# A change to a kernel

A Trainium2 kernel in raw Bass. Each change is traced through the code before it is run; then its result is given, and at the end why.

## The inputs

From the reference program:

~~~python
kernel_name = 'mk_lm_tower_d1_tok_ids256_r4_2f75c2'
~~~

The reference program's inputs, by name, type and shape:

~~~text
x: int32 [2, 1024]
L0_tok_emb_byte: float32 [64, 64]
L0_tok_hash_tables: float32 [4, 1024, 64]
L0_tok_Wq: float32 [64, 64]
L0_tok_bq: float32 [64]
L0_tok_conv_w: float32 [64, 1, 4]
L0_tok_conv_b: float32 [64]
L0_tok_Win: float32 [132, 128]
L0_tok_b_in: float32 [128]
L0_tok_Wg: float32 [128, 32]
L0_tok_bg: float32 [32]
L0_tok_Wi: float32 [128, 32]
L0_tok_bi: float32 [32]
L0_tok_Wo: float32 [32, 128]
L0_tok_bo: float32 [128]
L0_tok_ln_g: float32 [128]
L0_tok_ln_b: float32 [128]
L0_tok_mlp_w: float32 [3, 128, 128]
L0_tok_mlp_b: float32 [3, 128]
L0_tok_Wout: float32 [128, 64]
L0_tok_bout: float32 [64]
L0_attn_ln_gamma: float32 [64]
L0_attn_ln_beta: float32 [64]
L0_attn_Wq: float32 [64, 64]
L0_attn_bq: float32 [64]
L0_attn_Wk: float32 [64, 64]
L0_attn_bk: float32 [64]
L0_attn_Wv: float32 [64, 64]
L0_attn_bv: float32 [64]
L0_attn_Wpos: float32 [64, 64]
L0_attn_bpos: float32 [64]
L0_attn_Wo: float32 [64, 64]
L0_attn_bo: float32 [64]
L0_attn_u_bias: float32 [1, 4, 1, 16]
L0_attn_v_bias: float32 [1, 4, 1, 16]
L0_ffn_Wr: float32 [64, 8]
L0_ffn_br: float32 [8]
L0_ffn_W1: float32 [8, 64, 64]
L0_ffn_b1: float32 [8, 64]
L0_ffn_g1: float32 [8, 64]
L0_ffn_be1: float32 [8, 64]
L0_ffn_m1: float32 [8, 64]
L0_ffn_v1: float32 [8, 64]
L0_ffn_W2: float32 [8, 64, 64]
L0_ffn_b2: float32 [8, 64]
L0_ffn_g2: float32 [8, 64]
L0_ffn_be2: float32 [8, 64]
L0_ffn_m2: float32 [8, 64]
L0_ffn_v2: float32 [8, 64]
L0_ffn_Wo: float32 [8, 64, 64]
L0_ffn_bo: float32 [8, 64]
~~~

## The kernel

This version passes the check below. Parts that the changes do not touch are left out, as marked.

~~~python
from contextlib import ExitStack
import numpy as np
import concourse.bass as bass
from concourse import mybir
F32 = mybir.dt.float32
BF16 = mybir.dt.bfloat16
I32 = mybir.dt.int32
U32 = mybir.dt.uint32
ALU = mybir.AluOpType
ACT = mybir.ActivationFunctionType
AX = mybir.AxisListType
P = 128
B, T = 2, 1024
NT = T // P
NC = 2
CT = T // NC
TC = CT // P
V = 64
E = 64
H = 128
SS = 32
NW = 4
WINDOWS = (2, 4, 8, 16)
OFFSETS = (1, 2, 4, 8)
BASE, MOD = 257, 1024
KC = 4
SCH = 32
NQ = 4
QT = T // NQ
QG = QT // SCH
NL = 3
NH, HD = 4, 16
REL = 30
NR = 2 * REL + 1
HALF = 64
LPAD = HALF + 1
PW = 192
WIN = 192
EDGE = 32
NP6 = 96
NE, NPAIR = 8, 4
EPS_LN, EPS_BN = 1e-5, 1e-3
RING = 12
EXPERT_UNITS = tuple(b * NC + c for c in range(NC) for b in range(B))
LAG = 3
BEHIND = 2
QKG = ((0, 0), (0, 1), (1, 0), (0, 2), (2, 0), (1, 1))
UNITS = B * NC
STEPS = 16
PROLOGUE = (
    ("windows", 0, 0), ("hidden", 0, 0), ("windows", 0, 1), ("hidden", 0, 1), ("tail", 0, 0), ("tail", 0, 1),
    ("tail", 0, 2), ("windows", 1, 0), ("tail", 0, 3), ("hidden", 1, 0), ("windows", 1, 1), ("tail", 0, 4), ("tail", 0, 5),
    ("tail", 0, 6), ("hidden", 1, 1), ("tail", 0, 7), ("tail", 0, 8), ("setup", 0, 0), ("setup", 0, 1), ("tail", 1, 0),
    ("setup", 0, 2), ("setup", 0, 3), ("tail", 1, 1), ("setup", 0, 4), ("tail", 1, 2), ("setup", 0, 5), ("tail", 1, 3),
    ("setup", 0, 6), ("tail", 1, 4))
BESIDE = {k: (("tail", 1, 5 + k),) for k in range(4)} | {4 + k: (("setup", 1, k),) for k in range(7)} | {
    STEPS * UNITS + LAG + 10: (("norm", 0, 0),), STEPS * UNITS + LAG + 11: (("norm", 0, 1),),
    STEPS * UNITS + LAG + 13: (("norm", 0, 2),), STEPS * UNITS + LAG + 14: (("route", 0, 1),),
    STEPS * UNITS + LAG + 15: (("route", 0, 2),)}
EPILOGUE = (
    ("weigh", UNITS - 1, 6), ("route", 0, 3), ("weigh", UNITS - 1, 7), ("kept", UNITS - 1), ("finish", UNITS - 1, 0),
    ("finish", UNITS - 1, 1), ("pair", 0), ("finish", UNITS - 1, 2), ("pair", 1),
    ("finish", UNITS - 1, 3), ("finish", UNITS - 1, 4), ("norm", 1, 0), ("pair", 2), ("norm", 1, 1), ("pair", 3),
    ("pair", 4), ("norm", 1, 2), ("pair", 5), ("route", 1, 1), ("pair", 6), ("route", 1, 2), ("route", 1, 3),
    *(("pair", g) for g in range(7, 2 * B * NPAIR)))
FINISH = (4, 5, 6, 8, 9)
def order():
    steps = list(PROLOGUE)
    for t in range(STEPS * (UNITS + 1) + LAG):
        if t < STEPS * UNITS:
            steps.append(("maxima", *divmod(t, STEPS)))
        e = t - STEPS - LAG
        if e >= 0:
            steps.append(("exps", *divmod(e, STEPS)))
            u, k = divmod(e - 4, STEPS)
            if u >= 0 and k % 2 == 0:
                steps.append(("weigh", u, k // 2))
            u, k = divmod(e - STEPS, STEPS)
            if u >= 0 and k == 3:
                steps.append(("kept", u))
            if u >= 0 and k in FINISH:
                steps.append(("finish", u, FINISH.index(k)))
        u = (t + 1 - LAG) // STEPS - 1
        if t == STEPS * (u + 1) + LAG - 1 and 0 <= u < UNITS:
            steps.append(("rows", u))
        steps += BESIDE.get(t, ())
    return (*steps, *EPILOGUE)
def tower_bank(b):
    return 0 if b else 4
def max_bank(u):
    return 0 if u else 4
def f2_bank(g):
    return 2 if g < B * NPAIR or g % 2 else 6
def constants():
    power = [1]
    for _ in range(max(WINDOWS) - 1):
        power.append(power[-1] * BASE % MOD)
    band = np.zeros((P, 2, NW, P), np.float32)
    for k, w in enumerate(WINDOWS):
        for j in range(w):
            for t in range(P):
                src = t - j
                band[src % P, 0 if src >= 0 else 1, k, t] = power[j]
    n = np.arange(NR, dtype=np.float32)[:, None]
    div = np.exp(np.arange(0, E, 2, dtype=np.float32) * np.float32(-np.log(10000.0) / E)).astype(np.float32)
    ang = n * div
    enc = np.stack([np.sin(ang), np.cos(ang)], axis=-1).reshape(NR, E).astype(np.float32)
    heads = (np.arange(E)[:, None] // HD == np.arange(NH)[None, :]).astype(np.float32)
    start = (np.arange(QT) % SCH == 0).astype(np.float32)
    pair = (np.arange(NE)[:, None, None] == 2 * np.arange(NPAIR)[None, :, None] + np.arange(P)[None, None, :] // E)
    return {
        "band": band.reshape(P, -1),
        "ident": np.eye(P, dtype=np.float32),
        "encT": np.ascontiguousarray(enc.T),
        "heads": heads,
        "start": np.broadcast_to(start, (P, QT)).copy(),
        "pair": pair.astype(np.float32).reshape(NE, NPAIR * P),
        "iota": np.arange(P, dtype=np.float32)[:, None],
    }
PACK128 = (("mlp", NL * H), ("wg", SS), ("wi", SS), ("wout", E), ("wo4", H), ("fwo", NPAIR * E), ("start", QT))
PACK64 = (("winh", H), ("aqk", 2 * E), ("av", E), ("wpos", E), ("encT", NR), ("ao", E), ("wr", NE), ("w1", NE * E),
          ("heads", NH))
COLS = (("b_in", 1), ("ln_g", 1), ("ln_b", 1), ("mlp_b", NL), ("bg", 1), ("bi", 1), ("conv_b", 1), ("gamma", 1),
        ("beta", 1), ("bqk", 1), ("u", 1), ("v", 1), ("bpos", 1), ("bo", 1), ("convw", KC // 2), ("f1", 5 * NPAIR), ("f2", 5 * NPAIR))
ROWS = (("bq", E), ("bout", E), ("bv", E), ("ao_b", E), ("br", NE))
def spans(pack):
    at, out = 0, {}
    for name, n in pack:
        out[name] = (at, at + n)
        at += n
    return out, at
S128, N128 = spans(PACK128)
S64, N64 = spans(PACK64)
SCOL, NCOL = spans(COLS)
SROW, NROW = spans(ROWS)
def tower(nc, a):
    with ExitStack() as ctx:
        def sb(name, shape, dt=F32):
            return ctx.enter_context(nc.sbuf_tensor(name, shape, dt))
        made = {}
        def sem(name):
            if name not in made:
                made[name] = ctx.enter_context(nc.semaphore(name))
            return made[name]
        ps = ctx.enter_context(nc.psum_tensor("ps", [P, 8, 512], F32))
        bank = [ps[:, i, :] for i in range(8)]
# ... lines 147 to 149 left out
        iota, pair = sb("iota", [P, 1]), sb("pair", [P, NPAIR, P])
# ... lines 151 to 179 left out
        act_s = sb("act_s", [H, NC, CT])
        qsc, qbi, vbi, bgh = sb("qsc", [P, 1]), sb("qbi", [P, 1]), sb("vbi", [E, 1]), sb("bgh", [P, 1])
        htok = sb("htok", [P, B * NT, E])
# ... lines 183 to 186 left out
        lnT = sb("lnT", [P, B * T])[:]
        qk32 = act_s[:].rearrange("p c t -> p (c t)")
        hfTf = hfT[:].rearrange("p b t -> p (b t)")
        qv, wT = hfTf[:, 0:T], hfTf[:, T:2 * T]
# ... lines 191 to 195 left out
        pad = probf.rearrange("p (c n h w) -> p c n h w", c=NC, n=TC, h=NH)
        bias = sb("bias", [P, B, NT, NH, WIN])
        pend = sb("pend", [P, B, NT, NH, 2])
        mx = sb("mx", [P, B, NT, NH, 3])
        junk = sb("junk", [P, 2, WIN], BF16)
        tv = sb("tv", [P, 3, TC, NH])
        tr = sb("tr", [P, 3, TC, NH])
        tp = sb("tp", [P, 3, 3, TC, NH], BF16)
        identb = sb("identb", [P, P], BF16)
        den = sb("den", [P, TC, NH])
        xnf = xn[:].rearrange("p c n h -> p (c n h)")
        ctxn = xnf[:, 0:TC * E].rearrange("p (n e) -> p n e", e=E)
        rw = xnf[:, TC * E:TC * (E + NE)].rearrange("p (n e) -> p n e", e=NE)
        rwf = rw.rearrange("p n e -> p (n e)")
        w2bd = scan[:, 0:2, :].rearrange("p a (b t) -> p (a b) t", t=P)
        fsc, fbi = sb("fsc", [P, 2, NPAIR]), sb("fbi", [P, 2, NPAIR])
        bo8 = sb("bo8", [NE, E])
        rwm = sb("rwm", [P, TC])
        ff = bias[:, 0].rearrange("p n h w -> p (n h w)").rearrange("p (s t) -> p s t", t=CT)
        f1, f3 = ff[:, 0:2], ff[:, 4:4 + NPAIR]
        f2 = (ff[:, 2], ff[:, 3], act_s[:, 0, :], act_s[:, 1, :])
        wbc = (ff[:, 4 + NPAIR:4 + 2 * NPAIR], sb("wbc1", [P, NPAIR, CT])[:])
        spare = bias[:, 1].rearrange("p n h w -> p (n h w)").bitcast(I32)
        xrep, xsh = spare[0:V + NW, 0:B * T], spare[0:V + NW, B * T:2 * B * T]
        def c128(name):
            return w128[:, S128[name][0]:S128[name][1]]
        def c64(name, n=E):
            return w64[0:n, S64[name][0]:S64[name][1]]
        def col(name, i=0, n=P):
            return cols[0:n, SCOL[name][0] + i:SCOL[name][0] + i + 1]
        def row(name, *mid):
            r = rows[:, SROW[name][0]:SROW[name][1]]
            for k in mid:
                r = r.rearrange("p (o n) -> p o n", o=1).to_broadcast([P, k, r.shape[-1]])
            return r
        def padding(c, at, to, of):
            rows_ = pad[:, c].rearrange("p n h w -> p (n h) w")
            return rows_[:, :, at:to], rows_[:, :, of:of + 1].to_broadcast([P, TC * NH, to - at])
        skew = a["skew"]
        block = ctx.enter_context(nc.Block())
        @block.sync
        def _(sp):
            def load(name, dst, src):
                sp.dma_start(dst, src).then_inc(sem(name), 16)
# ... lines 240 to 257 left out
            for b in range(B):
# ... lines 259 to 262 left out
                def stack(parts):
                    for i in parts:
                        sp.wait_ge(sem(f"part_out{i}"), 16 * (b + 1))
                        for g, pair_ in enumerate(QKG):
                            for side, st in enumerate((qst, kst)):
                                if pair_[side] == i:
                                    load(f"stacked{b}", st[HD * g:HD * g + HD, b, :, :],
                                         a["parts"][b, i, side].rearrange("h d t -> d h t"))
                stack((0,))
                for c in range(NC):
# ... lines 273 to 281 left out
                    for g in range(2):
                        half = bias[HALF * g:HALF * g + HALF, b, ns].rearrange("p n h w -> p (n h) w")
                        sp.dma_start(half[:, :, HALF * g:HALF * g + 2 * HALF], skewed(skew, b, ns, g)
                                     ).then_inc(sem(f"biased{i}"), 16)
            sp.wait_ge(sem("w2_zero"), 1)
            for e in range(2):
# ... lines 288 to 294 left out
        def _(pool):
            def after(ins, name, n):
                ins.then_inc(sem(name), 1)
                pool.wait_ge(sem(name), n)
# ... lines 299 to 323 left out
                        after(nc.gpsimd.tensor_copy(corner, score.to_broadcast([HALF, TC * NH, HALF])), "corners", n_corners)
            pool.wait_ge(sem("states"), NQ * B)
            nc.gpsimd.memset(w2bd, 0.0).then_inc(sem("w2_zero"), 1)
        @block.scalar
        def _(act):
            def af(out, in_, func, done, **kw):
                nc.scalar.activation(out, in_, func, **kw).then_inc(sem(done), 1)
            act.wait_ge(sem("ld_w"), 16 * 4)
            def windows(b, c):
                i = b * NC + c
                act.wait_ge(sem("sc_shift"), i + 1)
                af(sc[:].rearrange("p n k -> p (n k)"), sc[:].rearrange("p n k -> p (n k)"), ACT.Exp, "sc_exp",
                   scale=E ** -0.5)
            def hidden(b, c):
# ... lines 338 to 349 left out
                af(hT[:, i * CT:(i + 1) * CT], bank[3], ACT.Silu, "h0", bias=col("b_in"))
            def tail(b, k):
                if k == 0:
                    act.wait_ge(sem("pe_gd"), b + 1)
# ... lines 354 to 374 left out
            def square(i):
                act.wait_ge(sem("centered"), i + 1)
                af(lb.rearrange("p n e -> p (n e)"), la.rearrange("p n e -> p (n e)"), ACT.Square, "squared")
            def setup(b, k):
                if k == 0:
                    square(b)
# ... lines 381 to 386 left out
                elif k == 3:
                    for c in range(NC):
                        act.wait_ge(sem("pe_qk"), b * NC + c + 1)
                        af(qk32[:, c * CT:(c + 1) * CT], bank[tower_bank(b) + c], ACT.Identity, "qk32", scale=qsc[:],
                           bias=qbi[:])
                    if b:
                        act.wait_ge(sem("pe_pos"), b * NT)
                    for c in range(NC):
                        af(qv[0:E, c * CT:(c + 1) * CT], bank[tower_bank(b) + c][0:E, :], ACT.Identity, "qv", scale=0.25,
                           bias=vbi[:])
                elif k >= 5:
                    c = k - 5
                    if b:
                        act.wait_ge(sem(f"skew_out{c}"), 16 * b)
                        act.wait_ge(sem("corners"), 2 * (c + 1))
                    for n in range(c * TC, (c + 1) * TC):
                        act.wait_ge(sem("pe_pos"), b * NT + n + 1)
                        af(pad[:, c, n % TC, :, LPAD:LPAD + NR],
                           bank[tower_bank(b) + n % 2][:, 0:NH * NR].rearrange("p (h r) -> p h r", h=NH), ACT.Copy, "padmid")
                    act.wait_ge(sem("padmid"), b * NT + (c + 1) * TC)
                    af(*padding(c, 0, LPAD, LPAD), ACT.Copy, "padded")
                    af(*padding(c, LPAD + NR, PW, LPAD + NR - 1), ACT.Copy, "padded")
            def exps(u, j):
                if u == 0 and j == 0:
                    act.wait_ge(sem("corners"), 2 * UNITS)
                    for c in range(NC):
                        act.wait_ge(sem(f"skew_out{c}"), 16 * B)
                for e in (2 * (STEPS * u + j), 2 * (STEPS * u + j) + 1):
                    act.wait_ge(sem("pe_s"), e + 1)
                    if e >= RING:
                        act.wait_ge(sem("pe_pv"), (e - RING) // NH + 1)
                    af(prob[:, e % RING, :], bank[4 + e % 2], ACT.Exp, "exp")
            def rows(u):
                act.wait_ge(sem("pe_rows"), u + 1)
                b, c = divmod(u, NC)
                for h in range(NH):
                    af(qst[NP6:NP6 + 9, b, h, c * CT:(c + 1) * CT], bank[6][32 * h:32 * h + 9, :], ACT.Copy, "rows_in")
            def kept(u):
                act.wait_ge(sem("pe_pv"), NT * (u + 1))
                if u:
                    act.wait_ge(sem("pe_ctx"), u)
                af(ctxs, bank[7], ACT.Copy, "ctxs")
            def finish(u, k):
                if k == 2:
                    act.wait_ge(sem("pe_ctxnT"), u + 1)
                    af(ctxT, bank[6][0:E, :], ACT.Copy, "ctxT")
            def norm_step(c, k):
                if k == 0:
                    square(B + c)
                elif k == 2:
                    for b in range(B):
                        act.wait_ge(sem("pe_lnT"), (B + c) * 2 + b + 1)
                        u = b * NC + c
                        af(lnT[0:E, u * CT:(u + 1) * CT], bank[4 * c + b][0:E, :], ACT.Copy, "lnT")
            def route(c, k):
                if k == 1:
                    act.wait_ge(sem("rw_shift"), c + 1)
                    af(rwf, rwf, ACT.Exp, "rw_exp")
                elif k == 2:
                    act.wait_ge(sem("pe_wT"), c + 1)
                    af(wT[0:NE, c * CT:(c + 1) * CT], bank[4 * c + 3][0:NE, :], ACT.Copy, "wT")
                elif k == 3:
                    for p in range(NPAIR):
                        act.wait_ge(sem("pe_wbc"), c * NPAIR + p + 1)
                        af(wbc[c][:, p, :], bank[4 * c + p % 2], ACT.Copy, "wbc")
            def first_activation(g):
                p = g % NPAIR
                act.wait_ge(sem("pe_f1"), g + 1)
                if g >= 2:
                    act.wait_ge(sem("pe_f2"), g - 1)
                af(f1[:, g % 2, :], bank[g % 2], ACT.Relu, "f1", scale=fsc[:, 0, p:p + 1], bias=fbi[:, 0, p:p + 1])
            def pair_step(g):
                p = g % NPAIR
                if g == 0:
                    act.wait_ge(sem("fcols"), 1)
                    first_activation(g)
                if g + 1 < UNITS * NPAIR:
                    first_activation(g + 1)
                act.wait_ge(sem("pe_f2"), g + 1)
                if g >= 4:
                    act.wait_ge(sem("f3"), g - 3)
                af(f2[g % 4], bank[f2_bank(g)], ACT.Relu, "f2", scale=fsc[:, 1, p:p + 1], bias=fbi[:, 1, p:p + 1])
            steps = {"windows": windows, "hidden": hidden, "tail": tail, "setup": setup, "exps": exps, "rows": rows,
                     "kept": kept, "finish": finish, "norm": norm_step, "route": route, "pair": pair_step}
            for what, *at in order():
                if what in steps:
                    steps[what](*at)
        @block.vector
        def _(dve):
            n_chain = [0]
            v = nc.vector
            def link(ins):
                n_chain[0] += 1
                ins.then_inc(sem("dve_chain"), 1)
                dve.wait_ge(sem("dve_chain"), n_chain[0])
            def rsqrt(x, n):
                y, t = rs[:, 0:n], rt[:, 0:n]
                link(v.tensor_scalar(t.bitcast(I32), x.bitcast(I32), 1, None, ALU.logical_shift_right))
                link(v.tensor_scalar(y.bitcast(I32), t.bitcast(I32), -1.0, float(0x5F3759DF), ALU.mult, ALU.add))
                for _ in range(3):
                    link(v.scalar_tensor_tensor(t, y, -0.5, y, ALU.mult, ALU.mult))
                    link(v.tensor_tensor(t, t, x, ALU.mult))
                    link(v.scalar_tensor_tensor(y, t, 1.5, y, ALU.add, ALU.mult))
# ... lines 490 to 519 left out
            v.tensor_copy(identb[:], ident[:]).then_inc(sem("tab"), 1)
            v.tensor_scalar(nstart[:], c128("start"), -1.0, 1.0, ALU.mult, ALU.add).then_inc(sem("tab"), 1)
            v.tensor_scalar(bgh[:], col("bg"), 0.5, None, ALU.mult).then_inc(sem("tab"), 1)
            v.memset(qsc[0:E, :], 0.25).then_inc(sem("tab"), 1)
# ... lines 524 to 539 left out
            def windows(b, c):
# ... lines 541 to 560 left out
                v.tensor_reduce(hf[:], prod[:].rearrange("p n k e -> p n e k"), AX.X, ALU.add).then_inc(sem("hf"), 1)
            def tail(b, k):
                if k == 0:
                    dve.wait_ge(sem("th"), b + 1)
# ... lines 565 to 618 left out
                elif 5 <= k < 5 + NL:
                    for c in range(NC):
# ... lines 621 to 623 left out
                        dve.wait_ge(sem("pe_mlp"), i + 1)
                        v.tensor_tensor(h, h, act_s[:, c, :], ALU.add).then_inc(sem("mlp_add"), 1)
                elif k == 5 + NL:
                    dve.wait_ge(sem("pe_out"), b + 1)
                    v.tensor_tensor(htok[:, b * NT:(b + 1) * NT, :], bank[tower_bank(b)].rearrange("p (n e) -> p n e", n=NT),
                                    row("bout", NT), ALU.add).then_inc(sem("htok"), 1)
            over = lambda x: x.rearrange("p (b n o) -> p b n o", b=2, o=1).to_broadcast([P, 2, TC, E])
            la4, lc2 = la.rearrange("p (b n) e -> p b n e", b=2), lc[:].rearrange("p (b n) -> p b n", b=2)
            def center(i, h):
                if i:
                    dve.wait_ge(sem("pe_lnT"), NC * i)
                link(v.tensor_reduce(lc2, h, AX.X, ALU.add))
                link(v.tensor_scalar(lc[:], lc[:], 1.0 / E, None, ALU.mult))
                v.tensor_tensor(la4, h, over(lc[:]), ALU.subtract).then_inc(sem("centered"), 1)
            def scale(i, twice):
                dve.wait_ge(sem("squared"), i + 1)
                dve.wait_ge(sem("centered"), i + 1)
                link(v.tensor_reduce(lc[:], lb, AX.X, ALU.add))
                if twice:
                    link(v.tensor_scalar(rv[:, 0:NT], lc[:], (1.0 + EPS_LN) / E, EPS_LN + EPS_LN ** 2, ALU.mult, ALU.add))
                else:
                    link(v.tensor_scalar(rv[:, 0:NT], lc[:], 1.0 / E, EPS_LN, ALU.mult, ALU.add))
                rsqrt(rv[:, 0:NT], NT)
                v.tensor_tensor(la4, la4, over(rs[:, 0:NT]), ALU.mult).then_inc(sem("ln"), 1)
            def setup(b, k):
                if k == 0:
                    dve.wait_ge(sem("htok"), b + 1)
                    center(b, htok[:, b * NT:(b + 1) * NT, :].rearrange("p (c n) e -> p c n e", c=NC))
                elif k == 1:
                    scale(b, True)
                elif k == 4:
                    dve.wait_ge(sem("qk32"), NC * (b + 1))
# ... lines 656 to 664 left out
                    dve.wait_ge(sem("st_set"), 3)
                    v.tensor_tensor(vt[:, b, :, :, 0:HD], bank[tower_bank(b) + 2].rearrange("p (n h d) -> p n h d", n=NT, h=NH),
                                    rows[:, SROW["bv"][0]:SROW["bv"][1]].rearrange("p (o h d) -> p o h d", o=1, h=NH)
                                    .to_broadcast([P, NT, NH, HD]), ALU.add).then_inc(sem("vt"), 1)
                elif k == 5:
                    dve.wait_ge(sem("pe_far"), b + 1)
                    v.tensor_copy(pend[:, b].rearrange("p n h f -> p (n h f)"), bank[tower_bank(b) + 3][:, 0:NT * NH * 2]
                                  ).then_inc(sem("far"), 1)
            def region_max(u, j):
                b, c = divmod(u, NC)
                if j == 0:
                    dve.wait_ge(sem(f"biased{u}"), 16 * 2)
                    dve.wait_ge(sem("corners"), 2 * (u + 1))
                    dve.wait_ge(sem("far"), b + 1)
                h, n = j % NH, c * TC + j // NH
                i = STEPS * u + j
                t0 = n * P
                lo, hi = max(0, t0 - EDGE), min(T, t0 - EDGE + WIN)
                dve.wait_ge(sem("pe_m"), i + 1)
                s1024 = ps[:, max_bank(u) + 2 * (i % 2):max_bank(u) + 2 * (i % 2) + 2, :].rearrange("p a t -> p (a t)")
                if lo:
                    v.tensor_reduce(mx[:, b, n, h, 0:1], s1024[:, 0:lo], AX.X, ALU.max)
                if hi < T:
                    v.tensor_reduce(mx[:, b, n, h, 2:3], s1024[:, hi:T], AX.X, ALU.max)
                o = lo - (t0 - EDGE)
                if i >= 2:
                    dve.wait_ge(sem("mx"), i - 1)
                v.tensor_tensor_reduce(out=junk[:, i % 2, 0:hi - lo], in0=s1024[:, lo:hi],
                                       in1=bias[:, b, n, h, o:o + hi - lo], scale=1.0, scalar=-3.0e38,
                                       op0=ALU.add, op1=ALU.max, accum_out=mx[:, b, n, h, 1:2]).then_inc(sem("mx"), 1)
                if j == STEPS - 1:
                    max_rows(u)
            def max_rows(u):
                b, c = divmod(u, NC)
                ns = slice(c * TC, (c + 1) * TC)
                far, m3 = pend[:, b, ns], mx[:, b, ns]
                dve.wait_ge(sem("mx"), 16 * (u + 1))
                if u:
                    dve.wait_ge(sem("pe_rows"), u)
                link(v.tensor_tensor(m3[:, :, :, 0], m3[:, :, :, 0], far[:, :, :, 0], ALU.add))
                link(v.tensor_tensor(m3[:, :, :, 2], m3[:, :, :, 2], far[:, :, :, 1], ALU.add))
                link(v.tensor_reduce(tv[:, 0], m3, AX.X, ALU.max, negate=True))
                link(v.tensor_copy(tv[:, 1], far[:, :, :, 0]))
                link(v.tensor_tensor(tv[:, 2], far[:, :, :, 1], far[:, :, :, 0], ALU.subtract))
                p3 = [tp[:, :, q].rearrange("p a n h -> p a (n h)") for q in range(3)]
                x, r = tv[:].rearrange("p a n h -> p a (n h)"), tr[:].rearrange("p a n h -> p a (n h)")
                link(v.tensor_copy(p3[0], x))
                link(v.tensor_tensor(r, x, p3[0], ALU.subtract))
                link(v.tensor_copy(p3[1], r))
                v.tensor_tensor(p3[2], r, p3[1], ALU.subtract).then_inc(sem("tp"), 1)
            def normalize(u):
                dve.wait_ge(sem("pe_ctx"), u + 1)
                t4 = bank[6].rearrange("p (n h d) -> p n h d", n=TC, h=NH)
                link(v.reciprocal(den[:], t4[:, :, :, HD]))
                for n in range(TC):
                    v.tensor_tensor(ctxn[:, n].rearrange("p (h d) -> p h d", h=NH), t4[:, n, :, 0:HD],
                                    den[:, n].rearrange("p (h o) -> p h o", o=1).to_broadcast([P, NH, HD]),
                                    ALU.mult).then_inc(sem("ctxn"), 1)
            def residual(u):
                h = htok[:, u * TC:(u + 1) * TC, :]
                link(v.tensor_tensor(h, h, row("ao_b", TC), ALU.add))
                dve.wait_ge(sem("pe_ao"), u + 1)
                v.tensor_tensor(h, h, bank[6][:, 0:TC * E].rearrange("p (n e) -> p n e", n=TC), ALU.add
                                ).then_inc(sem("htok"), 1)
            def finish(u, k):
                if k == 1:
                    normalize(u)
                elif k == 4:
                    residual(u)
            def norm_step(c, k):
                if k == 0:
                    dve.wait_ge(sem("htok"), B + (B - 1) * NC + c + 1)
                    center(B + c, htok[:].rearrange("p (b m) e -> p b m e", b=B)[:, :, c * TC:(c + 1) * TC, :])
                elif k == 1:
                    scale(B + c, False)
            def route(c, k):
                if k == 1:
                    dve.wait_ge(sem("pe_r"), c + 1)
                    over = rwm[:].rearrange("p (n o) -> p n o", o=1).to_broadcast([P, TC, NE])
                    if c:
                        dve.wait_ge(sem("pe_wT"), c)
# ... lines 746 to 753 left out
            def combine(e):
                u = EXPERT_UNITS[e]
                dve.wait_ge(sem("pe_f3"), NPAIR * (e + 1))
                v.tensor_tensor(fin[:, u * TC:(u + 1) * TC, :], htok[:, u * TC:(u + 1) * TC, :],
                                bank[3][:, 0:TC * E].rearrange("p (n e) -> p n e", n=TC), ALU.add
                                ).then_inc(sem("fin"), 1)
            def pair_step(g):
                e, p = divmod(g, NPAIR)
                dve.wait_ge(sem("wbc"), NPAIR * (e // B) + p + 1)
                dve.wait_ge(sem("f2"), g + 1)
                if e:
                    dve.wait_ge(sem("pe_f3"), g - NPAIR + 1)
                v.tensor_tensor(f3[:, p, :], f2[g % 4], wbc[e // B][:, p, :], ALU.mult).then_inc(sem("f3"), 1)
                if e and p == BEHIND - 1:
                    combine(e - 1)
                if g == UNITS * NPAIR - 1:
                    combine(e)
            steps = {"windows": windows, "tail": tail, "setup": setup, "maxima": region_max, "finish": finish,
                     "norm": norm_step, "route": route, "pair": pair_step}
            for what, *at in order():
                if what in steps:
                    steps[what](*at)
        @block.tensor
        def _(pe):
            mm = nc.tensor.matmul
            def tr_(out, in_, n=P):
                return nc.tensor.transpose(out, in_, ident[0:n, 0:n])
            pe.wait_ge(sem("ld_ident"), 16)
            pe.wait_ge(sem("xf"), 1)
# ... lines 783 to 796 left out
            def windows(b, c):
                i = b * NC + c
                for q in ((0, 1) if i == 0 else (i + 1,) if i + 1 < B * NC else ()):
                    if q >= 2:
                        pe.wait_ge(sem("sc_shift"), q - 1)
                    for n in range(TC):
                        t0 = (q * TC + n) * P
                        last = mm(bank[q % 2 * 2][:, n * E:(n + 1) * E], onehot[0:V, t0:t0 + P], qtab[:], start=True, stop=True)
                    last.then_inc(sem("pe_q"), 1)
            def hidden(b, c):
# ... lines 807 to 822 left out
                mm(bank[3], c64("winh"), cf[:], start=False, stop=True).then_inc(sem("pe_h0"), 1)
            def tail(b, k):
                if k == 0:
                    pe.wait_ge(sem("h0"), NC * (b + 1))
# ... lines 827 to 878 left out
            def ln_transposes(i, first):
                pe.wait_ge(sem("ln"), i + 1)
                for c in range(2):
                    for n in range(TC):
                        last = tr_(bank[first + c][0:E, n * P:(n + 1) * P], la[:, c * TC + n, :])
                    last.then_inc(sem("pe_lnT"), 1)
            def setup(b, k):
                if k == 2:
                    ln_transposes(b, tower_bank(b) + 2)
# ... lines 888 to 904 left out
                            last = mm(bank[tower_bank(b) + 3][:, n * 2 * NH:(n + 1) * 2 * NH], qv[:, n * P:(n + 1) * P],
                                      posb[:, :, 0::NR - 1], start=True, stop=True)
                        last.then_inc(sem("pe_far"), 1)
                    for n in range(c * TC, (c + 1) * TC):
                        if n >= 2:
                            pe.wait_ge(sem("padmid"), b * NT + n - 1)
                        mm(bank[tower_bank(b) + n % 2][:, 0:NH * NR], qv[:, n * P:(n + 1) * P],
                           posb[:].rearrange("e h r -> e (h r)"), start=True, stop=True).then_inc(sem("pe_pos"), 1)
            def max_scores(u, j):
                b, c = divmod(u, NC)
                h, n = j % NH, c * TC + j // NH
                i = STEPS * u + j
                if c == 0 and j == 0:
                    pe.wait_ge(sem(f"stacked{b}"), 16 * 12)
                    pe.wait_ge(sem("st_set"), 3)
                if u <= 1 and j == 0:
                    pe.wait_ge(sem("vt"), u + 1)
                    pe.wait_ge(sem("far"), u + 1)
                    pe.wait_ge(sem("padmid"), NT * (u + 1))
                if i >= 2:
                    pe.wait_ge(sem("mx"), i - 1)
                for a_ in range(2):
                    last = mm(bank[max_bank(u) + 2 * (i % 2) + a_], qst[0:NP6, b, h, n * P:(n + 1) * P],
                              kst[0:NP6, b, h, a_ * 512:(a_ + 1) * 512], start=True, stop=True)
                last.then_inc(sem("pe_m"), 1)
            def key_scores(u, i):
                b, c = divmod(u, NC)
                k, h = divmod(i, NH)
                e = u * NT * NH + i
                if i < NH:
                    pe.wait_ge(sem("rows_in"), NH * u + i + 1)
                if i == 0:
                    pe.wait_ge(sem(f"biased{u}"), 16 * 2)
                    pe.wait_ge(sem("corners"), 2 * (u + 1))
                if e >= 2:
                    pe.wait_ge(sem("exp"), e - 1)
                o = bank[4 + e % 2]
                t0 = c * CT
                left, right = min(max(k * P, t0), t0 + CT), min(max((k + 1) * P, t0), t0 + CT)
                def product(rows_, s0, s1, q0, q1, at, stop):
                    return mm(o[at:at + s1 - s0, q0 - t0:q1 - t0], kst[0:rows_, b, h, s0:s1], qst[0:rows_, b, h, q0:q1],
                              start=True, stop=stop)
                def position(j0, j1, n, at, q0=0, q1=P):
                    return mm(o[at:at + j1 - j0, n * P + q0 - t0:n * P + q1 - t0], bias[:, b, n, h, j0:j1],
                              ident[:, q0:q1], start=False, stop=True)
                if left > t0:
                    last = product(NP6 + 9, k * P, (k + 1) * P, t0, left, 0, True)
                if right < t0 + CT:
                    last = product(NP6 + 6, k * P, (k + 1) * P, right, t0 + CT, 0, True)
                before, after = t0 <= (k - 1) * P < t0 + CT, t0 <= (k + 1) * P < t0 + CT
                if left < right:
                    product(NP6 + 3, k * P, (k + 1) * P, left, right, 0, False)
                    last = position(EDGE, EDGE + P, k, 0)
                if before:
                    product(NP6 + 3, k * P, k * P + EDGE, k * P - EDGE, k * P, 0, False)
                if after:
                    product(NP6 + 3, (k + 1) * P - EDGE, (k + 1) * P, (k + 1) * P, (k + 1) * P + EDGE, P - EDGE, False)
                if before:
                    last = position(EDGE + P, WIN, k - 1, 0, P - EDGE, P)
                if after:
                    last = position(0, EDGE, k + 1, P - EDGE, 0, EDGE)
                last.then_inc(sem("pe_s"), 1)
            def weigh(u, k):
                b = u // NC
                pe.wait_ge(sem("exp"), (u * NT + k + 1) * NH)
                if u and k == 0:
                    pe.wait_ge(sem("ctxs"), u)
                for h in range(NH):
                    last = mm(bank[7][32 * h:32 * h + 32, :], vt[:, b, k, h, :], prob[:, ((u * NT + k) * NH + h) % RING, :],
                              start=(k == 0), stop=(k == NT - 1))
                last.then_inc(sem("pe_pv"), 1)
            def exps(u, j):
                key_scores(u, 2 * j)
                key_scores(u, 2 * j + 1)
            def rows(u):
                if u >= 2:
                    pe.wait_ge(sem("htok"), B + u - 1)
                pe.wait_ge(sem("tp"), u + 1)
                for h in range(NH):
                    for n in range(TC):
                        last = mm(bank[6][32 * h:32 * h + 9, n * P:(n + 1) * P],
                                  tp[:, :, :, n, h].rearrange("p a q -> p (a q)"), identb[:], start=True, stop=True)
                last.then_inc(sem("pe_rows"), 1)
            def finish(u, k):
                if k == 0:
                    pe.wait_ge(sem("ctxs"), u + 1)
                    pe.wait_ge(sem("rows_in"), NH * min(u + 2, UNITS))
                    for n in range(TC):
                        last = tr_(bank[6][:, n * P:(n + 1) * P], ctxs[:, n * P:(n + 1) * P])
                    last.then_inc(sem("pe_ctx"), 1)
                elif k == 2:
                    pe.wait_ge(sem("ctxn"), TC * (u + 1))
                    for n in range(TC):
                        last = tr_(bank[6][0:E, n * P:(n + 1) * P], ctxn[:, n, :])
                    last.then_inc(sem("pe_ctxnT"), 1)
                elif k == 3:
                    pe.wait_ge(sem("ctxT"), u + 1)
# ... lines 1002 to 1004 left out
                    last.then_inc(sem("pe_ao"), 1)
            def norm_step(c, k):
                if k == 2:
                    if c:
                        pe.wait_ge(sem("exp"), UNITS * NT * NH)
                    else:
                        pe.wait_ge(sem("mx"), UNITS * STEPS)
                    ln_transposes(B + c, 4 * c)
            def route(c, k):
                if k == 1:
                    pe.wait_ge(sem("lnT"), 2 * (B + c + 1))
                    if c:
                        pe.wait_ge(sem("htok"), B + UNITS)
                    for n in range(TC):
                        o, t0 = bank[4 * c + 2][:, n * NE:(n + 1) * NE], c * CT + n * P
# ... lines 1020 to 1027 left out
                elif k == 3:
                    pe.wait_ge(sem("wT"), c + 1)
                    pe.wait_ge(sem("ld_f"), 16 * 4)
                    for p in range(NPAIR):
                        if p >= 2:
                            pe.wait_ge(sem("wbc"), NPAIR * c + p - 1)
                        mm(bank[4 * c + p % 2], pair[:, p, :], wT[:, c * CT:(c + 1) * CT], start=True, stop=True
                           ).then_inc(sem("pe_wbc"), 1)
            def first_layer(g):
                u, p = EXPERT_UNITS[g // NPAIR], g % NPAIR
                if g >= 2:
                    pe.wait_ge(sem("f1"), g - 1)
                mm(bank[g % 2], c64("w1", P)[:, p * P:(p + 1) * P], lnT[:, u * CT:(u + 1) * CT],
                   start=True, stop=True).then_inc(sem("pe_f1"), 1)
            def third_layer(g):
                e, p = divmod(g, NPAIR)
                t0 = EXPERT_UNITS[e] % NC * CT
                pe.wait_ge(sem("f3"), g + 1)
                if e and not p:
                    pe.wait_ge(sem("fin"), e)
                for n in range(TC):
                    o = bank[3][:, n * E:(n + 1) * E]
                    if not p:
                        mm(o, wT[0:NE, t0 + n * P:t0 + (n + 1) * P], bo8[:], start=(n == 0), stop=False)
                    last = mm(o, f3[:, p, n * P:(n + 1) * P], c128("fwo")[:, p * E:(p + 1) * E],
                              start=False, stop=(p == NPAIR - 1 and n == TC - 1))
                last.then_inc(sem("pe_f3"), 1)
            def pair_step(g):
                e, p = divmod(g, NPAIR)
                if g == 0:
                    pe.wait_ge(sem("wbc"), NPAIR)
                    first_layer(g)
                if g + 1 < UNITS * NPAIR:
                    first_layer(g + 1)
                pe.wait_ge(sem("f1"), g + 1)
                if g:
                    pe.wait_ge(sem("f2"), g)
                mm(bank[f2_bank(g)], w2bd[:, p, :], f1[:, g % 2, :], start=True, stop=True).then_inc(sem("pe_f2"), 1)
                if g >= BEHIND:
                    third_layer(g - BEHIND)
                if g == UNITS * NPAIR - 1:
                    for k in range(g - BEHIND + 1, g + 1):
                        third_layer(k)
            steps = {"windows": windows, "hidden": hidden, "tail": tail, "setup": setup, "maxima": max_scores,
                     "exps": exps, "rows": rows, "weigh": weigh, "finish": finish, "norm": norm_step, "route": route,
                     "pair": pair_step}
            for what, *at in order():
                if what in steps:
                    steps[what](*at)
def skewed(skew, b, ns, g):
    flat = skew[b, ns].rearrange("n h p c -> (n h) (p c)")
    at = HALF * g * PW + LPAD - 2
    return flat[:, at:at + HALF * (PW - 1)].rearrange("m (i c) -> i m c", c=PW - 1)[:, :, 0:2 * HALF]
def layout(inputs):
    w = {k: np.asarray(v) for k, v in inputs.items()}
# ... lines 1083 to 1089 left out
    w128 = {
        "mlp": t("mlp_w").transpose(1, 0, 2).reshape(H, NL * H), "wg": t("Wg"), "wi": t("Wi"), "wout": t("Wout"),
        "wo4": np.tile(t("Wo"), (NQ, 1)),
        "fwo": f("Wo").reshape(NPAIR, 2 * E, E).transpose(1, 0, 2).reshape(P, NPAIR * E), "start": k["start"],
    }
    w64 = {
# ... lines 1096 to 1099 left out
    cols = {
        "b_in": v1(t("b_in")), "ln_g": v1(t("ln_g")), "ln_b": v1(t("ln_b")), "mlp_b": t("mlp_b").T,
        "bg": np.tile(v1(t("bg")), (NQ, 1)), "bi": np.tile(v1(t("bi")), (NQ, 1)), "conv_b": tall(v1(t("conv_b"))),
# ... lines 1103 to 1118 left out
def kernel(**inputs):
    import concourse.bacc as bacc
    from concourse.bass_utils import run_bass_kernel_spmd
    nc = bacc.Bacc("TRN2", target_bir_lowering=False, num_devices=1)
    arrays = {k: np.ascontiguousarray(v) for k, v in layout(inputs).items()}
    tensors = {k: nc.dram_tensor("in_" + k, v.shape, mybir.dt.from_np(v.dtype), kind="ExternalInput").ap()
               for k, v in arrays.items()}
    tensors["out"] = nc.dram_tensor("result", (B, T, E), F32, kind="ExternalOutput").ap()
    tensors["skew"] = nc.dram_tensor("skewed", (B, NT, NH, P, PW), F32).ap()
    tensors["parts"] = nc.dram_tensor("query_key_parts", (B, 3, 2, NH, HD, T), BF16).ap()
    tower(nc, tensors)
    return run_bass_kernel_spmd(nc, [{"in_" + k: v for k, v in arrays.items()}], core_ids=[0]).results[0]["result"]
~~~

## The check

Each version is built for the chip and then run in the instruction-level simulator with its race detector on. The run must end, and the outputs must be finite and agree with the reference within bounds. A version can fail by a data race, a semaphore race, a deadlock, NaN or inf, wrong values, a read of memory that it has not written, or a refusal by the build. The simulator fills memory that was never written with NaN and refuses most reads of bytes that still belong to an earlier tile.

## Change 1, to the kernel above

~~~diff
--- before.py
+++ after.py
@@ -53,16 +53,18 @@
     ("tail", 0, 6), ("hidden", 1, 1), ("tail", 0, 7), ("tail", 0, 8), ("setup", 0, 0), ("setup", 0, 1), ("tail", 1, 0),
     ("setup", 0, 2), ("setup", 0, 3), ("tail", 1, 1), ("setup", 0, 4), ("tail", 1, 2), ("setup", 0, 5), ("tail", 1, 3),
     ("setup", 0, 6), ("tail", 1, 4))
-BESIDE = {k: (("tail", 1, 5 + k),) for k in range(4)} | {4 + k: (("setup", 1, k),) for k in range(7)} | {
-    STEPS * UNITS + LAG + 10: (("norm", 0, 0),), STEPS * UNITS + LAG + 11: (("norm", 0, 1),),
-    STEPS * UNITS + LAG + 13: (("norm", 0, 2),), STEPS * UNITS + LAG + 14: (("route", 0, 1),),
-    STEPS * UNITS + LAG + 15: (("route", 0, 2),)}
+BESIDE = {k: (("tail", 1, 5 + k),) for k in range(4)} | {
+    4: (("setup", 1, 0), ("setup", 1, 1)), 5: (("setup", 1, 2),), 7: (("setup", 1, 3),),
+    10: (("setup", 1, 4), ("setup", 1, 5)), 12: (("setup", 1, 6),)} | {
+    STEPS * (UNITS - 1) + LAG + 10: (("norm", 0, 0),), STEPS * (UNITS - 1) + LAG + 11: (("norm", 0, 1),),
+    STEPS * UNITS: (("norm", 0, 2),), STEPS * UNITS + 1: (("route", 0, 1),), STEPS * UNITS + 2: (("route", 0, 2),),
+    STEPS * UNITS + 3: (("route", 0, 3),)} | {
+    STEPS * UNITS + 5 + 3 * g: (("pair", g),) for g in range(4)}
 EPILOGUE = (
-    ("weigh", UNITS - 1, 6), ("route", 0, 3), ("weigh", UNITS - 1, 7), ("kept", UNITS - 1), ("finish", UNITS - 1, 0),
-    ("finish", UNITS - 1, 1), ("pair", 0), ("finish", UNITS - 1, 2), ("pair", 1),
-    ("finish", UNITS - 1, 3), ("finish", UNITS - 1, 4), ("norm", 1, 0), ("pair", 2), ("norm", 1, 1), ("pair", 3),
-    ("pair", 4), ("norm", 1, 2), ("pair", 5), ("route", 1, 1), ("pair", 6), ("route", 1, 2), ("route", 1, 3),
-    *(("pair", g) for g in range(7, 2 * B * NPAIR)))
+    ("weigh", UNITS - 1, 6), ("weigh", UNITS - 1, 7), ("kept", UNITS - 1), ("pair", 4), ("finish", UNITS - 1, 0),
+    ("finish", UNITS - 1, 1), ("finish", UNITS - 1, 2), ("finish", UNITS - 1, 3), ("finish", UNITS - 1, 4),
+    ("norm", 1, 0), ("pair", 5), ("norm", 1, 1), ("pair", 6), ("norm", 1, 2), ("route", 1, 1), ("pair", 7),
+    ("route", 1, 2), ("route", 1, 3), *(("pair", g) for g in range(8, 2 * B * NPAIR)))
 FINISH = (4, 5, 6, 8, 9)
 def order():
     steps = list(PROLOGUE)
@@ -90,7 +92,7 @@
 def max_bank(u):
     return 0 if u else 4
 def f2_bank(g):
-    return 2 if g < B * NPAIR or g % 2 else 6
+    return 2 if g < B * NPAIR + 2 or g % 2 else 6
 def constants():
     power = [1]
     for _ in range(max(WINDOWS) - 1):
@@ -211,10 +213,11 @@
         fsc, fbi = sb("fsc", [P, 2, NPAIR]), sb("fbi", [P, 2, NPAIR])
         bo8 = sb("bo8", [NE, E])
         rwm = sb("rwm", [P, TC])
-        ff = bias[:, 0].rearrange("p n h w -> p (n h w)").rearrange("p (s t) -> p s t", t=CT)
-        f1, f3 = ff[:, 0:2], ff[:, 4:4 + NPAIR]
-        f2 = (ff[:, 2], ff[:, 3], act_s[:, 0, :], act_s[:, 1, :])
-        wbc = (ff[:, 4 + NPAIR:4 + 2 * NPAIR], sb("wbc1", [P, NPAIR, CT])[:])
+        ff = [bias[:, b, 0:TC].rearrange("p n h w -> p (n h w)")[:, k * CT:(k + 1) * CT] for b in range(B)
+              for k in range(TC * NH * WIN // CT)]
+        f1, f3 = ff[0:2], ff[6:6 + NPAIR]
+        f2 = (ff[2], ff[3], act_s[:, 0, :], act_s[:, 1, :])
+        wbc = ((ff[4], ff[5], ff[10], ff[11]), [sb(f"wbc1_{p}", [P, CT])[:] for p in range(NPAIR)])
         spare = bias[:, 1].rearrange("p n h w -> p (n h w)").bitcast(I32)
         xrep, xsh = spare[0:V + NW, 0:B * T], spare[0:V + NW, B * T:2 * B * T]
         def c128(name):
@@ -418,7 +421,7 @@
                     af(prob[:, e % RING, :], bank[4 + e % 2], ACT.Exp, "exp")
             def rows(u):
                 act.wait_ge(sem("pe_rows"), u + 1)
-                b, c = divmod(u, NC)
+                c, b = divmod(u, B)
                 for h in range(NH):
                     af(qst[NP6:NP6 + 9, b, h, c * CT:(c + 1) * CT], bank[6][32 * h:32 * h + 9, :], ACT.Copy, "rows_in")
             def kept(u):
@@ -448,13 +451,13 @@
                 elif k == 3:
                     for p in range(NPAIR):
                         act.wait_ge(sem("pe_wbc"), c * NPAIR + p + 1)
-                        af(wbc[c][:, p, :], bank[4 * c + p % 2], ACT.Copy, "wbc")
+                        af(wbc[c][p], bank[4 * c + p % 2], ACT.Copy, "wbc")
             def first_activation(g):
                 p = g % NPAIR
                 act.wait_ge(sem("pe_f1"), g + 1)
                 if g >= 2:
                     act.wait_ge(sem("pe_f2"), g - 1)
-                af(f1[:, g % 2, :], bank[g % 2], ACT.Relu, "f1", scale=fsc[:, 0, p:p + 1], bias=fbi[:, 0, p:p + 1])
+                af(f1[g % 2], bank[g % 2], ACT.Relu, "f1", scale=fsc[:, 0, p:p + 1], bias=fbi[:, 0, p:p + 1])
             def pair_step(g):
                 p = g % NPAIR
                 if g == 0:
@@ -671,10 +674,10 @@
                     v.tensor_copy(pend[:, b].rearrange("p n h f -> p (n h f)"), bank[tower_bank(b) + 3][:, 0:NT * NH * 2]
                                   ).then_inc(sem("far"), 1)
             def region_max(u, j):
-                b, c = divmod(u, NC)
+                c, b = divmod(u, B)
                 if j == 0:
-                    dve.wait_ge(sem(f"biased{u}"), 16 * 2)
-                    dve.wait_ge(sem("corners"), 2 * (u + 1))
+                    dve.wait_ge(sem(f"biased{b * NC + c}"), 16 * 2)
+                    dve.wait_ge(sem("corners"), 2 * (b * NC + c + 1))
                     dve.wait_ge(sem("far"), b + 1)
                 h, n = j % NH, c * TC + j // NH
                 i = STEPS * u + j
@@ -695,7 +698,7 @@
                 if j == STEPS - 1:
                     max_rows(u)
             def max_rows(u):
-                b, c = divmod(u, NC)
+                c, b = divmod(u, B)
                 ns = slice(c * TC, (c + 1) * TC)
                 far, m3 = pend[:, b, ns], mx[:, b, ns]
                 dve.wait_ge(sem("mx"), 16 * (u + 1))
@@ -721,7 +724,8 @@
                                     den[:, n].rearrange("p (h o) -> p h o", o=1).to_broadcast([P, NH, HD]),
                                     ALU.mult).then_inc(sem("ctxn"), 1)
             def residual(u):
-                h = htok[:, u * TC:(u + 1) * TC, :]
+                c, b = divmod(u, B)
+                h = htok[:, (b * NC + c) * TC:(b * NC + c + 1) * TC, :]
                 link(v.tensor_tensor(h, h, row("ao_b", TC), ALU.add))
                 dve.wait_ge(sem("pe_ao"), u + 1)
                 v.tensor_tensor(h, h, bank[6][:, 0:TC * E].rearrange("p (n e) -> p n e", n=TC), ALU.add
@@ -733,7 +737,7 @@
                     residual(u)
             def norm_step(c, k):
                 if k == 0:
-                    dve.wait_ge(sem("htok"), B + (B - 1) * NC + c + 1)
+                    dve.wait_ge(sem("htok"), B + B * (c + 1))
                     center(B + c, htok[:].rearrange("p (b m) e -> p b m e", b=B)[:, :, c * TC:(c + 1) * TC, :])
                 elif k == 1:
                     scale(B + c, False)
@@ -763,7 +767,7 @@
                 dve.wait_ge(sem("f2"), g + 1)
                 if e:
                     dve.wait_ge(sem("pe_f3"), g - NPAIR + 1)
-                v.tensor_tensor(f3[:, p, :], f2[g % 4], wbc[e // B][:, p, :], ALU.mult).then_inc(sem("f3"), 1)
+                v.tensor_tensor(f3[p], f2[g % 4], wbc[e // B][p], ALU.mult).then_inc(sem("f3"), 1)
                 if e and p == BEHIND - 1:
                     combine(e - 1)
                 if g == UNITS * NPAIR - 1:
@@ -911,7 +915,7 @@
                         mm(bank[tower_bank(b) + n % 2][:, 0:NH * NR], qv[:, n * P:(n + 1) * P],
                            posb[:].rearrange("e h r -> e (h r)"), start=True, stop=True).then_inc(sem("pe_pos"), 1)
             def max_scores(u, j):
-                b, c = divmod(u, NC)
+                c, b = divmod(u, B)
                 h, n = j % NH, c * TC + j // NH
                 i = STEPS * u + j
                 if c == 0 and j == 0:
@@ -928,14 +932,14 @@
                               kst[0:NP6, b, h, a_ * 512:(a_ + 1) * 512], start=True, stop=True)
                 last.then_inc(sem("pe_m"), 1)
             def key_scores(u, i):
-                b, c = divmod(u, NC)
+                c, b = divmod(u, B)
                 k, h = divmod(i, NH)
                 e = u * NT * NH + i
                 if i < NH:
                     pe.wait_ge(sem("rows_in"), NH * u + i + 1)
                 if i == 0:
-                    pe.wait_ge(sem(f"biased{u}"), 16 * 2)
-                    pe.wait_ge(sem("corners"), 2 * (u + 1))
+                    pe.wait_ge(sem(f"biased{b * NC + c}"), 16 * 2)
+                    pe.wait_ge(sem("corners"), 2 * (b * NC + c + 1))
                 if e >= 2:
                     pe.wait_ge(sem("exp"), e - 1)
                 o = bank[4 + e % 2]
@@ -965,7 +969,7 @@
                     last = position(0, EDGE, k + 1, P - EDGE, 0, EDGE)
                 last.then_inc(sem("pe_s"), 1)
             def weigh(u, k):
-                b = u // NC
+                b = u % B
                 pe.wait_ge(sem("exp"), (u * NT + k + 1) * NH)
                 if u and k == 0:
                     pe.wait_ge(sem("ctxs"), u)
@@ -989,6 +993,7 @@
                 if k == 0:
                     pe.wait_ge(sem("ctxs"), u + 1)
                     pe.wait_ge(sem("rows_in"), NH * min(u + 2, UNITS))
+                    pe.wait_ge(sem("htok"), B + u)
                     for n in range(TC):
                         last = tr_(bank[6][:, n * P:(n + 1) * P], ctxs[:, n * P:(n + 1) * P])
                     last.then_inc(sem("pe_ctx"), 1)
@@ -1049,7 +1054,7 @@
                     o = bank[3][:, n * E:(n + 1) * E]
                     if not p:
                         mm(o, wT[0:NE, t0 + n * P:t0 + (n + 1) * P], bo8[:], start=(n == 0), stop=False)
-                    last = mm(o, f3[:, p, n * P:(n + 1) * P], c128("fwo")[:, p * E:(p + 1) * E],
+                    last = mm(o, f3[p][:, n * P:(n + 1) * P], c128("fwo")[:, p * E:(p + 1) * E],
                               start=False, stop=(p == NPAIR - 1 and n == TC - 1))
                 last.then_inc(sem("pe_f3"), 1)
             def pair_step(g):
@@ -1062,7 +1067,7 @@
                 pe.wait_ge(sem("f1"), g + 1)
                 if g:
                     pe.wait_ge(sem("f2"), g)
-                mm(bank[f2_bank(g)], w2bd[:, p, :], f1[:, g % 2, :], start=True, stop=True).then_inc(sem("pe_f2"), 1)
+                mm(bank[f2_bank(g)], w2bd[:, p, :], f1[g % 2], start=True, stop=True).then_inc(sem("pe_f2"), 1)
                 if g >= BEHIND:
                     third_layer(g - BEHIND)
                 if g == UNITS * NPAIR - 1:
~~~

### Trace

**Step 1. The diff in order.**
- `BESIDE`: setup(1,0..6) at t=4,4,5,7,10,10,12. norm(0,·) moves to t=61, 62, 64, route(0,1..3) to 65, 66, 67, pairs 0..3 to 69, 72, 75, 78.
- `EPILOGUE`: pair 4 before finish(3,0); pairs 5, 6, 7 between the norm and route steps of c=1.
- `f2_bank`: bank 2 for g<10 or odd g, else bank 6.
- `ff`: twelve 512-column slices, six in `bias[:,0,0:TC]` and six in `bias[:,1,0:TC]`. f1=0,1; f2=2,3 plus act_s; wbc0=4,5,10,11; f3=6..9; wbc1 becomes four tensors.
- ACT, DVE and PE: unit u becomes `c, b = divmod(u, B)`; the biased and corners waits use b*NC+c; weigh uses u % B.
- residual: htok index b*NC+c. norm waits `htok` ≥ B+B*(c+1).
- finish(u,0) on PE: new wait `htok` ≥ B+u.
- List indexing for f1, f3, wbc.

**Step 2. Shapes.** One half is TC*NH*WIN = 4*4*192 = 3072 floats, so k runs 0..5 and the slices fill it exactly. Each slice is [P,512]. `f3[p][:, n*P:(n+1)*P]` and `w2bd[:,p,:], f1[g%2]` keep their shapes. wbc1 has the same 8 KiB in total. No growth.

**Step 3. Unit order.** Units are now (b,c) = (0,0), (1,0), (0,1), (1,1). Is batch 1 ready for unit 1 at t=16? setup(1,6) is at t=12. The PE test `if c == 0 and j == 0` fires for u=0 (stacked0) and u=1 (stacked1). `u <= 1` waits vt 2, far 2, padmid 16, so banks 0..3 are drained before unit 1 uses them. Unit 0 uses banks 4..7 beside setup(1), which uses 0..3. DVE waits biased2, corners 6 and far 2. Unit 2 waits biased1 and corners 4, both lower counts already reached in Pool's order. Closed.

**Step 4. Is any divmod left stale?** ACT rows, region_max, max_rows, max_scores, key_scores, weigh and residual all changed. kept, normalize and finish use unit-local buffers (the ao product is partly left out). combine and first_layer use EXPERT_UNITS = 0,2,1,3, which are b*NC+c numbers, matching the `lnT` columns and htok rows. exps only uses running e. All agree.

**Step 5. Bank 6.** rows(1) at t=34; finish(0,0..4) at t=39, 40, 41, 43, 44; rows(2) at t=50 waits htok ≥ 3, residual(0). finish(1,·) at 55..60; rows(3) at t=66 waits htok ≥ 4. finish(2,·) at 71..76. finish(3,0) waits htok ≥ 5, met by residual(2) at t=76. The new wait at u=0 wants 2, which the tails give. Every producer is earlier in the common order, so there is no cycle.

**Step 6. norm(0,·).** At t=61 DVE waits htok ≥ 4: residual(0) and residual(1), the latter at t=60. These are exactly the two c=0 units. center(2) waits pe_lnT ≥ 4, from the two setups. norm(1,0) waits 6, all four residuals. norm(0,2) at t=64 writes banks 0,1, while maxima units 1..3 used 0..3: PE waits `mx` ≥ 64, and maxima(3,15) is at t=63. Closed. The declarations of la and lb are left out; in the passing order they were already used beside exps, and setup(1) used them beside maxima.

**Step 7. Do the ff slices overwrite live bias?** key_scores for block c reads `bias[:, b, n, ...]` with n=k, k-1 or k+1, each guarded to lie within t0..t0+CT. So c=1 units read only n=4..7. The last c=0 reader is key_scores(1,19) at t=44. The first write into ff is the wbc copy at t=67, after `pe_wbc`. That signal comes from a PE matmul after those reads; the Trainium skill states matmuls complete in program order, in the tensor engine page. DVE's maxima reads lie under PE's `mx` ≥ 64 wait, so they too precede pe_wbc. f3 in the b=1 half is written after f2, later still. Slots are distinct: 0,1 / 2,3 / 4,5,10,11 / 6..9. Closed.

**Step 8. Early route and pairs against attention.** route(0) uses banks 2, 3, 0, 1; pairs 0..4 use 0, 1, 2, 3. Attention uses 4..7. Disjoint. route(0,3) writes banks 0,1 after PE waited lnT ≥ 6 in route(0,1), and first_layer(0) waits wbc ≥ 4. Bank 3: wT ≥ 1 is awaited before third_layer(0). rw occupies xnf beyond TC*E, disjoint from ctxn, which finish(2) writes at t=72.

**Step 9. Pair chain.** DVE pair 4 waits pe_f3 ≥ 1, given by third_layer(0) at pair 2. Pair 5: third_layer(3), then combine(0) waits pe_f3 ≥ 4 and increments fin; third_layer(4) at pair 6 waits fin ≥ 1. Pair 9: combine(1) waits pe_f3 ≥ 8, from third_layer(7) in the same step. No circle.

**Step 10. first_layer(8) is issued in pair 7**, reading lnT of unit 1 (c=1). Pair 7 follows norm(1,2) and route(1,1), where PE waits lnT ≥ 8. Pairs 4..6 reach first_layer(7) at most, a c=0 unit. wbc1 is first needed at pair 8, after route(1,3). Closed.

**Step 11. f2 banks.** Each second-layer matmul waits f2 ≥ g, so repeated bank 2 is drained. Bank 6 is first used at g=10, after route(1,3) waited for wT ≥ 2; the intermediate route lines are left out. Before pair 10, bank 6 serves finish(3) and route(1,1), which waits htok ≥ 6. norm(1,2) on banks 4,5 waits for all exps.

**Step 12. combine(0) now precedes norm(1,1).** Would it disturb la if `fin` shared bytes with it? The declaration of fin is left out; nothing printed shows such sharing. Its htok operand is covered by norm's htok waits.

**Step 13. Coverage.** The loop ends at t=82: exps reach e=63, weigh(3,5) is done, and the epilogue adds weigh 6 and 7. All setup, norm, route and pair steps appear once, and no `BESIDE` keys collide.

**Step 14. Weighing.** No printed line yields a fault. The riskiest new access is ACT's wbc write into `bias[:, b, 0:TC]` during c=1 attention, closed by the t0 guards in key_scores, PE's `mx` ≥ 64 wait and `pe_wbc`. What remains is hidden aliasing of fin, la and lb. The forecast is a pass.

Verdict before the run: it passes the check (chance of passing: 85 in 100).

### Result

The version passed the check.

## Why change 1 passed

A near version failed with a data race:

~~~text
PsumBankConflict: PSUM bank conflict (core 0): PE WRITE(ps) and the earlier DVE READ(ps) both use PSUM bank 6, partitions 0-31, and nothing orders them: the earlier instruction is DVE instruction #602 and engine PE is only synchronized with DVE instructions through #600.
Prior Instruction I-2102 : DVE TensorTensor wait:S[pe_ao]>=3 out=[dt.float32@htok_set+256:[[1024, 128], [1, 256]]] in=[dt.float32@htok_set+256:[[1024, 128], [1, 256]], dt.float32@ps_set+3072:[[4096, 128], [1, 256]]] op=AluOpType.add  update:S[htok]++1
[cut]
~~~

From that version to this one:

~~~diff
--- before.py
+++ after.py
@@ -994,4 +994,5 @@
                     pe.wait_ge(sem("ctxs"), u + 1)
                     pe.wait_ge(sem("rows_in"), NH * min(u + 2, UNITS))
+                    pe.wait_ge(sem("htok"), B + u)
                     for n in range(TC):
                         last = tr_(bank[6][:, n * P:(n + 1) * P], ctxs[:, n * P:(n + 1) * P])
~~~

The tightest place is PSUM bank 6 at `finish(3,0)`. PE's transposes overwrite the bank that `residual(2)` reads on DVE.

Earlier reuses have a guard in `rows`: `pe.wait_ge(sem("htok"), B + u - 1)` orders PE behind residual(0) at `rows(2)` and residual(1) at `rows(3)`. No `rows(4)` exists. The waits on `ctxs` and `rows_in` follow ACT copies, which do not wait for residual(2).

Before the change, the early norm supplied the order. DVE waited `htok` ≥ 5 at t=77, after residual(2) at t=76, and PE's `norm(0,2)` waited for the resulting `ln`. The change moves that norm to t=61 with `htok` ≥ 4, so the chain now stops at residual(1).

The added `pe.wait_ge(sem("htok"), B + u)` asks for 5 at u=3, which residual(2) gives.

The near version lacks only that line. Its message names DVE #602, waiting `pe_ao` ≥ 3 and writing `htok_set+256`: residual(2). PE is synchronized only through #600, likely pair 2's `f3` increment, awaited by `third_layer(2)` in pair 4.

The deciding rule is the Trainium skill's PSUM page: two engines must not touch one bank and quadrant at once. The message reports the same conflict.

On a chip. No chip run of this version is shown, and a pass in the simulator leaves that open.

The trace in hindsight. The forecast was right. Step 5 decided it: "finish(3,0) waits htok ≥ 5, met by residual(2)" names the exact read and the line that orders it. It did not state that the old norm, through PE's `ln` wait in `norm(0,2)`, had been the former guard; step 6 gives only the new count of 4. Step 14 ranked the wbc write into `bias` as riskiest, while the near run points to bank 6. One clause of step 3 is false: `biased1` is a separate semaphore that the sync engine's DMAs raise, awaited at 32 like `biased2`, so it is no lower count reached in Pool's order. That holds only for `corners` 4 after 6. The outcome does not change, since DVE and PE wait on `biased1` themselves. Steps 4, 6, 11 and 12 leaned on left-out lines (the ao product, the declarations of la, lb and fin, the intermediate route lines). The pass settles the doubt over fin, la and lb for the simulator's check.

To carry over. When a step that waits on another engine is moved earlier and its awaited count lowered, list every later PSUM bank reuse that its wait had ordered in passing. Check that each, especially the last unit's, still has a wait reaching the bank's last reader.
